# A change to a kernel

A Trainium2 kernel in Tile for eight cores. Each change is traced through the code before it is run; then its result is given, and at the end why.

## The inputs

From the reference program:

~~~python
kernel_name = 'mk_flamingo_gated_d1_seqx_r4_f24a72'
~~~

The reference program's inputs, by name, type and shape, before any split over the cores:

~~~text
x: bfloat16 [32, 128, 512]
ctx_1024: bfloat16 [32, 128, 256]
fside_BxSx2_0: bfloat16 [32, 128, 2]
g_xattn: bfloat16 [1]
g_ffn: bfloat16 [1]
L0_xattn_Wq: bfloat16 [512, 512]
L0_xattn_Wkv: bfloat16 [256, 1024]
L0_xattn_Wout: bfloat16 [512, 512]
L0_xattn_bout: bfloat16 [512]
L0_ffn_w1: bfloat16 [2048, 512]
L0_ffn_b1: bfloat16 [2048]
L0_ffn_ln_g: bfloat16 [2048]
L0_ffn_ln_b: bfloat16 [2048]
L0_ffn_w2: bfloat16 [512, 2048]
L0_ffn_b2: bfloat16 [512]
~~~

## The kernel

This version passes the check below.

~~~python
import math
from contextlib import ExitStack
import ml_dtypes
import numpy as np
import concourse.bass as bass
from concourse import mybir
from concourse.libnrt import (
    PhysicalAddress,
    get_dma_mask_from_physical,
    logical_to_physical_core_id,
)
ALU = mybir.AluOpType
ACT = mybir.ActivationFunctionType
AX = mybir.AxisListType
ET = mybir.EngineType
BF = mybir.dt.bfloat16
F32 = mybir.dt.float32
U16 = mybir.dt.uint16
MAGIC = 12582912.0
EPS = 1e-5
RE = math.sqrt(1.0 + EPS)
SAFE = 240.0**2
ALLC = ("core_a", "core_b", "hbm")
def input_shard_spec():
    return {
        "x": (ALLC, None, None),
        "ctx_1024": (ALLC, None, None),
        "fside_BxSx2_0": (ALLC, None, None),
        "L0_ffn_w1": (ALLC, None),
        "L0_ffn_w2": (None, ALLC),
    }
def _consts():
    ident = np.eye(128, dtype=np.float32)
    perm = np.zeros((128, 128), np.float32)
    blk = np.zeros((128, 4, 32), np.float32)
    small = np.zeros((128, 4), np.float32)
    fq = np.zeros((2, 128), np.float64)
    for m in range(128):
        perm[m ^ 1, m] = -1.0 if m % 2 == 0 else 1.0
        d = m % 16
        fq[d // 8, m] = 10000.0 ** (-((d % 8) // 2) / 4.0) / (2 * math.pi)
        small[m, (m % 32) // 16] = 1.0
        small[m, 2] = 1.570796
        small[m, 3] = MAGIC
        for c in range(4):
            blk[m, c, 8 * c + m // 16] = 1.0
    bf = ml_dtypes.bfloat16
    hi = fq.astype(bf)
    mid = (fq - hi.astype(np.float64)).astype(bf)
    lo = (fq - hi.astype(np.float64) - mid.astype(np.float64)).astype(bf)
    freq = np.stack([hi, mid, lo]).reshape(3, 256)
    big = np.concatenate([ident, perm, blk.reshape(128, 128)], axis=1).astype(bf)
    return big, small, freq
def kernel(tc, ins, outs):
    nc = tc.nc
    V, A, G, T, SP = nc.vector, nc.scalar, nc.gpsimd, nc.tensor, nc.sync
    big, small, freq = _consts()
    big_d = nc.inline_tensor(big, name="cbig")
    small_d = nc.inline_tensor(small, name="csmall")
    freq_d = nc.inline_tensor(freq, name="cfreq")
    out = outs[0]
    groups = [list(range(8))]
    with ExitStack() as es:
        P = es.enter_context(tc.tile_pool(name="p", bufs=1))
        W = es.enter_context(tc.tile_pool(name="w", bufs=2))
        PS = es.enter_context(tc.tile_pool(name="ps", bufs=2, space=bass.MemoryType.PSUM))
        es2 = ExitStack()
        E = es2.enter_context(tc.tile_pool(name="e", bufs=1))
        def st(shape, dt, name):
            return P.tile(shape, dt, name=name)
        def et(shape, dt, name, bufs=1):
            return E.tile(shape, dt, name=name, bufs=bufs)
        cb = st([128, 384], BF, "cb")
        cs = st([128, 4], F32, "cs")
        x_s = st([128, 4, 512], BF, "x_s")
        wo = st([128, 4, 512], BF, "wo")
        gb_b = st([128, 2048], BF, "gb_b")
        bb_b = st([128, 2048], BF, "bb_b")
        b1p = st([128, 2048], BF, "b1p")
        bout_b = st([128, 512], BF, "bout_b")
        b2_b = st([128, 512], BF, "b2_b")
        gates = st([128, 2], BF, "gates")
        fq = et([3, 256], BF, "fq")
        pos3 = et([3, 512, 2], BF, "pos3")
        ctx_s = et([128, 4, 256], BF, "ctx_s")
        wkv = et([128, 2, 1024], BF, "wkv")
        wq = et([128, 4, 512], BF, "wq")
        w1s = et([128, 2, 512], BF, "w1s")
        w2s = et([128, 4, 256], BF, "w2s")
        xv = ins["x"].rearrange("b p f -> p b f")
        SP.dma_start(out=x_s[:, 0:2, :], in_=xv[:, 0:2, :])
        A.dma_start(out=ctx_s[:], in_=ins["ctx_1024"].rearrange("b p f -> p b f"))
        SP.dma_start(out=x_s[:, 2:4, :], in_=xv[:, 2:4, :])
        A.dma_start(out=cb[:], in_=big_d[:, :])
        SP.dma_start(
            out=pos3[:].rearrange("p t a -> p (t a)"),
            in_=ins["fside_BxSx2_0"].rearrange("b s a -> (b s a)").partition_broadcast(3),
        )
        A.dma_start(out=fq[:], in_=freq_d[:, :])
        A.dma_start(out=cs[:], in_=small_d[:, :])
        SP.dma_start(out=wkv[:], in_=ins["L0_xattn_Wkv"].rearrange("(c p) f -> p c f", p=128))
        SP.dma_start(out=wq[:], in_=ins["L0_xattn_Wq"].rearrange("(c p) f -> p c f", p=128))
        SP.dma_start(out=w1s[:], in_=ins["L0_ffn_w1"].rearrange("(c p) f -> p c f", p=128))
        SP.dma_start(out=w2s[:], in_=ins["L0_ffn_w2"].rearrange("(c p) f -> p c f", p=128))
        G.dma_start(out=gates[:, 0:1], in_=ins["g_xattn"][:].partition_broadcast(128))
        G.dma_start(out=gates[:, 1:2], in_=ins["g_ffn"][:].partition_broadcast(128))
        SP.dma_start(out=bout_b[:], in_=ins["L0_xattn_bout"][:].partition_broadcast(128))
        SP.dma_start(out=wo[:], in_=ins["L0_xattn_Wout"].rearrange("(c p) f -> p c f", p=128))
        SP.dma_start(out=b2_b[:], in_=ins["L0_ffn_b2"][:].partition_broadcast(128))
        SP.dma_start(out=gb_b[:], in_=ins["L0_ffn_ln_g"][:].partition_broadcast(128))
        SP.dma_start(out=bb_b[:], in_=ins["L0_ffn_ln_b"][:].partition_broadcast(128))
        ident = cb[:, 0:128]
        perm = cb[:, 128:256]
        wup = et([128, 512], BF, "wup")
        ones_bf = st([128, 128], BF, "ones_bf")
        ones_f = st([128, 128], F32, "ones_f")
        nhalf_c = st([128, 4], F32, "nhalf_c")
        vaug = st([128, 4, 32, 17], BF, "vaug")
        tg = st([128, 2], F32, "tg")
        warm = et([128, 1], F32, "warm")
        tb1 = et([128, 512], F32, "tb1")
        tb2 = st([128, 512], F32, "tb2")
        xb = st([128, 4, 512], F32, "xb")
        ctxT = et([128, 2, 512], BF, "ctxT")
        cosT = et([128, 512], BF, "cosT")
        sinT = et([128, 512], BF, "sinT")
        k_a = et([128, 512], F32, "tk")
        d_a = et([128, 512], F32, "td")
        mv = st([128, 4, 2], F32, "mv")
        rs1 = st([128, 4], F32, "rs1")
        xT = et([128, 4, 512], BF, "xT")
        kT = st([128, 4, 512], BF, "kT")
        qT = st([128, 4, 2, 512], BF, "qT")
        nrm = st([32, 2, 4], F32, "nrm")
        wsum = st([128, 2], F32, "wsum")
        junk = et([128, 1024], BF, "junk")
        wsum_all = st([128, 8, 2], F32, "wsum_all")
        C2 = cosT[:].unsqueeze(1).to_broadcast([128, 2, 512])
        S2 = sinT[:].unsqueeze(1).to_broadcast([128, 2, 512])
        def proj(cp, lhs, rhs, nk):
            ps = PS.tile([128, 2, 512], F32, name="proj", tag="S")
            for j in range(2):
                c = 2 * cp + j
                for kc in range(nk):
                    T.matmul(ps[:, j, :], lhsT=lhs(kc, c), rhs=rhs(kc), start=(kc == 0), stop=(kc == nk - 1))
            raw = et([128, 2, 512], BF, "raw", 2)
            A.copy(raw[:], ps[:])
            sq = et([128, 2, 512], BF, "sq", 4)
            G.tensor_tensor(sq[:], raw[:], raw[:], op=ALU.mult)
            return raw, sq
        def rot(raw):
            tcos = et([128, 2, 512], BF, "tcos", 2)
            tsin = et([128, 2, 512], BF, "tsin", 2)
            V.tensor_tensor(tcos[:], raw[:], C2, op=ALU.mult)
            V.tensor_tensor(tsin[:], raw[:], S2, op=ALU.mult)
            return tcos, tsin
        def rope(cp, ts, is_q):
            for j in range(2):
                c = 2 * cp + j
                pr = PS.tile([128, 512], F32, name="prope", tag="M")
                T.matmul(pr[:], lhsT=ident, rhs=ts[0][:, j, :], start=True, stop=False)
                T.matmul(pr[:], lhsT=perm, rhs=ts[1][:, j, :], start=False, stop=True)
                if is_q:
                    A.activation(qT[:, c, 0, :], pr[:], ACT.Identity, scale=cs[:, 0:1])
                    V.tensor_scalar(qT[:, c, 1, :], pr[:], cs[:, 1:2], None, op0=ALU.mult)
                else:
                    A.copy(kT[:, c, :], pr[:])
        def norms(sqs, i):
            pn = PS.tile([32, 512], F32, name="pnrm", tag="V")
            for c in range(4):
                T.matmul(pn[:], lhsT=cb[:, 256 + 32 * c : 288 + 32 * c], rhs=sqs[c // 2][:, c % 2, :], start=(c == 0), stop=(c == 3))
            V.tensor_reduce(nrm[:, i, :], pn[:].rearrange("p (b t) -> p b t", b=4), axis=AX.X, op=ALU.max)
        def values(b):
            ps = PS.tile([128, 512], F32, name="pvv", tag="M")
            for kc in range(2):
                T.matmul(ps[:], lhsT=ctxT[:, kc, b * 128 : (b + 1) * 128], rhs=wkv[:, kc, 512:1024], start=(kc == 0), stop=(kc == 1))
            A.copy(vaug[:, b, :, 0:16], ps[:].rearrange("p (h d) -> p h d", d=16))
        def stats(b):
            s6 = et([128, 6], F32, "s6", 4)
            V.bn_stats(s6[:], x_s[:, b, :])
            V.bn_aggr(mv[:, b, :], s6[:])
        def kproj(cp):
            return proj(cp, lambda kc, c: wkv[:, kc, c * 128 : (c + 1) * 128], lambda kc: ctxT[:, kc, :], 2)
        def qproj(cp):
            return proj(cp, lambda kc, c: wq[:, kc, c * 128 : (c + 1) * 128], lambda kc: xT[:, kc, :], 4)
        with tc.manual_schedule(engines={ET.PE, ET.DVE, ET.Activation, ET.Pool}):
            V.memset(wup[:], 0.0)
            V.memset(ones_bf[:], 1.0)
            V.memset(ones_f[:], 1.0)
            V.memset(nhalf_c[:], -0.5)
            A.activation(warm[:], nhalf_c[:, 0:1], ACT.Sin)
            G.memset(vaug[:, :, :, 16:17], 1.0)
            G.memset(b1p[:], 0.0)
            SP.dma_start(out=b1p[0:1, :], in_=ins["L0_ffn_b1"][:].unsqueeze(0))
            wu = PS.tile([128, 512], F32, name="wu", tag="M")
            for _ in range(9):
                T.matmul(wu[:], lhsT=ones_bf[:], rhs=wup[:], start=True, stop=True)
            stats(0)
            stats(1)
            for b in range(4):
                tp = PS.tile([128, 2, 128], BF, name="tpc", tag="V")
                for c in range(2):
                    T.transpose(tp[:, c, :], ctx_s[:, b, c * 128 : (c + 1) * 128], ident)
                (A.copy if b % 2 == 0 else V.tensor_copy)(ctxT[:, :, b * 128 : (b + 1) * 128], tp[:])
                if b == 1:
                    stats(2)
                    stats(3)
                    V.tensor_scalar(rs1[:], mv[:, :, 1], EPS, None, op0=ALU.add)
                    G.tensor_tensor(rs1[:], rs1[:], nhalf_c[:], op=ALU.pow)
            pa = PS.tile([128, 512], F32, name="pang", tag="M")
            T.matmul(pa[:], lhsT=fq[:, 0:128], rhs=pos3[:, :, 0], start=True, stop=False)
            T.matmul(pa[:], lhsT=fq[:, 128:256], rhs=pos3[:, :, 1], start=False, stop=True)
            for _ in range(5):
                T.matmul(wu[:], lhsT=ones_bf[:], rhs=wup[:], start=True, stop=True)
            A.activation(k_a[:], pa[:], ACT.Identity, bias=cs[:, 3:4])
            V.scalar_tensor_tensor(d_a[:], k_a[:], MAGIC, pa[:], op0=ALU.subtract, op1=ALU.subtract)
            A.activation(sinT[:], d_a[:], ACT.Sin, scale=-6.283185)
            A.activation(d_a[:], d_a[:], ACT.Abs)
            A.activation(cosT[:], d_a[:], ACT.Sin, scale=-6.283185, bias=cs[:, 2:3])
            k0, sk0 = kproj(0)
            k1, sk1 = kproj(1)
            xns = []
            for b in range(4):
                xn = et([128, 512], BF, "xn", 4)
                V.tensor_scalar(xn[:], x_s[:, b, :], mv[:, b, 0:1], rs1[:, b : b + 1], op0=ALU.subtract, op1=ALU.mult)
                xns.append(xn)
            for b in range(4):
                tp = PS.tile([128, 4, 128], BF, name="tpx", tag="V")
                for c in range(4):
                    T.transpose(tp[:, c, :], xns[b][:, c * 128 : (c + 1) * 128], ident)
                V.tensor_copy(xT[:, :, b * 128 : (b + 1) * 128], tp[:])
                if b % 2:
                    values(b // 2)
            t0 = rot(k0)
            t1 = rot(k1)
            A.activation(junk[:], w2s[:].rearrange("p a b -> p (a b)"), ACT.Abs, accum_out=wsum[:, 1:2])
            V.tensor_reduce(wsum[:, 0:1], w1s[:].rearrange("p a b -> p (a b)"), axis=AX.X, op=ALU.add, apply_absolute_value=True)
            with tc.collective(replica_groups=groups, shared_outs=[wsum_all[:]], sems=1) as cc:
                (recv,) = cc.sems
                inc = cc.remote_dma_broadcast_einops(wsum_all[:], wsum[:], remote_sem=recv, repeat="R p c -> S p R c")
                cc.wait_inc(recv, inc, acquire=[wsum_all[:]])
            q0, sq0 = qproj(0)
            rope(0, t0, False)
            q1, sq1 = qproj(1)
            t0 = rot(q0)
            rope(0, t0, True)
            rope(1, t1, False)
            t1 = rot(q1)
            norms((sk0, sk1), 0)
            rope(1, t1, True)
            norms((sq0, sq1), 1)
            A.activation(tg[:], gates[:], ACT.Tanh)
            values(2)
            values(3)
            nn = st([32, 4], F32, "nn")
            viol = st([32, 4], BF, "viol")
            flag = st([1, 1], mybir.dt.int32, "flag")
            V.tensor_tensor(nn[:], nrm[:, 0, :], nrm[:, 1, :], op=ALU.mult)
            V.tensor_scalar(viol[:], nn[:], SAFE, None, op0=ALU.is_gt)
            pf = PS.tile([1, 4], F32, name="pflag", tag="V")
            T.matmul(pf[:], lhsT=ones_bf[0:32, 0:1], rhs=viol[:], start=True, stop=True)
            V.tensor_reduce(flag[:], pf[:], axis=AX.X, op=ALU.max)
            G.tensor_scalar(tb1[:], bout_b[:], tg[:, 0:1], None, op0=ALU.mult)
            for b in range(4):
                G.tensor_tensor(xb[:, b, :], x_s[:, b, :], tb1[:], op=ALU.add)
        def normalize_heads(po, at):
            for a in range(2):
                pov = po[a][:, 0:272].rearrange("p (h e) -> p h e", e=17)
                rec = W.tile([128, 16], F32, name="rec")
                V.reciprocal(rec[:], pov[:, :, 16])
                V.tensor_tensor(at[:, a], pov[:, :, 0:16], rec[:].unsqueeze(2).to_broadcast([128, 16, 16]), op=ALU.mult)
        def out_proj(at):
            tp = PS.tile([128, 4, 128], BF, name="tpa", tag="M")
            atf = at[:].rearrange("p a h d -> p (a h d)")
            for c in range(4):
                T.transpose(tp[:, c, :], atf[:, c * 128 : (c + 1) * 128], ident)
            aT = W.tile([128, 4, 128], BF, name="aT")
            V.tensor_copy(aT[:], tp[:])
            pr = PS.tile([128, 512], F32, name="pout", tag="M")
            for c in range(4):
                T.matmul(pr[:], lhsT=aT[:, c, :], rhs=wo[:, c, :], start=(c == 0), stop=(c == 3))
            return pr
        def head(c, g, par):
            return c * 8 + g * 2 + par
        rv = nc.values_load(flag[0:1, 0:1], min_val=0, max_val=128)
        with tc.If(rv != 0):
            with tc.For_i(0, 4) as bi:
                tok = bass.ds(bi * 128, 128)
                kb = W.tile([128, 4, 128], BF, name="skb", bufs=1)
                qb = W.tile([128, 4, 2, 128], BF, name="sqb", bufs=1)
                vb = W.tile([128, 32, 17], BF, name="svb", bufs=1)
                V.tensor_copy(kb[:], kT[:, :, tok])
                V.tensor_copy(qb[:], qT[:, :, :, tok])
                V.tensor_copy(vb[:], vaug[:, bass.ds(bi, 1)].rearrange("p o h e -> p (o h) e"))
                po = [PS.tile([128, 512], F32, name="po", tag="V") for _ in range(2)]
                for u in range(4):
                    cp, gp = u // 2, u % 2
                    ps = PS.tile([128, 2, 4, 128], F32, name="sQ", tag="S")
                    for cj in range(2):
                        for par in range(2):
                            for gj in range(2):
                                g, c = 2 * gp + gj, 2 * cp + cj
                                T.matmul(
                                    ps[:, gj, 2 * cj + par, :],
                                    lhsT=qb[32 * g : 32 * g + 32, c, par, :],
                                    rhs=kb[32 * g : 32 * g + 32, c, :],
                                    start=True,
                                    stop=True,
                                )
                    mx = W.tile([128, 2, 4], F32, name="smx")
                    V.tensor_reduce(mx[:], ps[:], axis=AX.X, op=ALU.max)
                    sh = W.tile([128, 2, 4, 128], F32, name="ssh", bufs=1)
                    V.tensor_tensor(sh[:], ps[:], mx[:].unsqueeze(3).to_broadcast([128, 2, 4, 128]), op=ALU.subtract)
                    pq = W.tile([128, 8, 128], BF, name="spq", bufs=1)
                    A.activation(pq[:].rearrange("p a b -> p (a b)"), sh[:].rearrange("p a b c -> p (a b c)"), ACT.Exp, scale=0.25)
                    tq = PS.tile([128, 8, 128], BF, name="stq", tag="M")
                    for i in range(8):
                        T.transpose(tq[:, i, :], pq[:, i, :], ident)
                    pt = W.tile([128, 8, 128], BF, name="spt", bufs=1)
                    V.tensor_copy(pt[:], tq[:])
                    for i in range(8):
                        h = head(2 * cp + (i % 4) // 2, 2 * gp + i // 4, i % 2)
                        T.matmul(
                            po[h // 16][:, (h % 16) * 17 : (h % 16) * 17 + 17],
                            lhsT=pt[:, i, :],
                            rhs=vb[:, h, :],
                            start=True,
                            stop=True,
                        )
                at = W.tile([128, 2, 16, 16], BF, name="at")
                normalize_heads(po, at)
                pr = out_proj(at)
                xbi = xb[:, bass.ds(bi, 1), :].rearrange("p o f -> p (o f)")
                V.scalar_tensor_tensor(xbi, pr[:], tg[:, 0:1], xbi, op0=ALU.mult, op1=ALU.add)
            V.memset(vaug[:, :, :, 0:16], 0.0)
            V.memset(qT[:], 0.0)
        ws2 = st([128, 2], F32, "ws2")
        wmean = st([128, 2], F32, "wmean")
        wm127 = st([128, 2], F32, "wm127")
        winv = st([128, 2], F32, "winv")
        w1m = et([128, 4, 256], BF, "w1m")
        w2m = et([128, 2, 512], BF, "w2m")
        w1g = st([128, 8, 1024], BF, "w1g")
        w2g = st([128, 8, 1024], BF, "w2g")
        def weights_scale():
            V.tensor_reduce(ws2[:], wsum_all[:].rearrange("p r c -> p c r"), axis=AX.X, op=ALU.add)
            pw = PS.tile([128, 2], F32, name="pw", tag="M")
            T.matmul(pw[:], lhsT=ones_f[:], rhs=ws2[:], start=True, stop=True)
            V.tensor_scalar(wmean[:], pw[:], 1.0 / 1048576.0, 1e-5, op0=ALU.mult, op1=ALU.max)
            V.reciprocal(winv[:], wmean[:])
            for op in range(2):
                for i, w in enumerate((w1s, w2s)):
                    wf = w[:].rearrange("p a b -> p (a b)")
                    if op == 0:
                        V.tensor_scalar(wf, wf, winv[:, i : i + 1], 192.0, op0=ALU.mult, op1=ALU.add)
                    else:
                        V.tensor_scalar(wf, wf, 191.0, 193.0, op0=ALU.max, op1=ALU.min)
            G.tensor_scalar(wm127[:], wmean[:], 1.0 / 127.0, None, op0=ALU.mult)
            G.tensor_tensor(wm127[:, 1:2], wm127[:, 1:2], tg[:, 1:2], op=ALU.mult)
        def weights_t():
            tp = PS.tile([128, 4, 256], BF, name="tpw1", tag="M")
            for j in range(2):
                for c in range(4):
                    T.transpose(tp[:, c, j * 128 : (j + 1) * 128], w1s[:, j, c * 128 : (c + 1) * 128], ident)
            V.tensor_scalar(w1m[:], tp[:], 192.0, None, op0=ALU.subtract)
            tp = PS.tile([128, 2, 512], BF, name="tpw2", tag="M")
            for o in range(4):
                for j in range(2):
                    T.transpose(tp[:, j, o * 128 : (o + 1) * 128], w2s[:, o, j * 128 : (j + 1) * 128], ident)
            V.tensor_scalar(w2m[:], tp[:], 192.0, None, op0=ALU.subtract)
        fin = st([128, 4, 512], BF, "fin")
        po_, at_, aT_, x2_, cx_, mv_, f2_, xq_, xqT_, x2b_, pe_ = ({} for _ in range(11))
        rec_ = {}
        h_, sm_, y_, q_, my_, df_, qt_, pm_, aw_, pz_ = ({} for _ in range(10))
        def scores(i):
            b, u = i // 4, i % 4
            tok = slice(b * 128, (b + 1) * 128)
            cp, gp = u // 2, u % 2
            ps = PS.tile([128, 2, 2, 2, 128], F32, name="sS", tag="S")
            for cj in range(2):
                c = 2 * cp + cj
                for gj in range(2):
                    g = 2 * gp + gj
                    T.matmul(
                        ps[:, gj, cj],
                        lhsT=kT[32 * g : 32 * g + 32, c, tok],
                        rhs=qT[32 * g : 32 * g + 32, c, :, tok],
                        start=True,
                        stop=True,
                    )
            pe = W.tile([128, 2, 2, 2, 128], BF, name="pexp", bufs=3)
            A.activation(pe[:].rearrange("p a b c d -> p (a b c d)"), ps[:].rearrange("p a b c d -> p (a b c d)"), ACT.Exp, scale=0.25)
            pe_[i] = pe
        def weighted(i):
            b, u = i // 4, i % 4
            cp, gp = u // 2, u % 2
            if gp == 0:
                po_[b, cp] = PS.tile([128, 512], F32, name="po", tag="V")
            for cj in range(2):
                for gj in range(2):
                    for par in range(2):
                        h = head(2 * cp + cj, 2 * gp + gj, par)
                        T.matmul(
                            po_[b, cp][:, (h % 16) * 17 : (h % 16) * 17 + 17],
                            lhsT=pe_[i][:, gj, cj, par, :],
                            rhs=vaug[:, b, h, :],
                            start=True,
                            stop=True,
                        )
        def norm_rec(b, a):
            rec_[b, a] = W.tile([128, 16], F32, name="rec3", bufs=3)
            V.reciprocal(rec_[b, a][:], po_[b, a][:, 0:272].rearrange("p (h e) -> p h e", e=17)[:, :, 16])
        def norm_at(b, a):
            if a == 0:
                at_[b] = W.tile([128, 2, 16, 16], BF, name="at")
            pov = po_[b, a][:, 0:272].rearrange("p (h e) -> p h e", e=17)
            V.tensor_tensor(at_[b][:, a], pov[:, :, 0:16], rec_[b, a][:].unsqueeze(2).to_broadcast([128, 16, 16]), op=ALU.mult)
        def heads_t(b):
            tp = PS.tile([128, 4, 128], BF, name="tpa", tag="M")
            atf = at_[b][:].rearrange("p a h d -> p (a h d)")
            for c in range(4):
                T.transpose(tp[:, c, :], atf[:, c * 128 : (c + 1) * 128], ident)
            aT_[b] = W.tile([128, 4, 128], BF, name="aT")
            A.copy(aT_[b][:], tp[:])
        def out_res(b, rec_next=None, at_next=None):
            pr = PS.tile([128, 512], F32, name="pout", tag="M")
            for c in range(4):
                T.matmul(pr[:], lhsT=aT_[b][:, c, :], rhs=wo[:, c, :], start=(c == 0), stop=(c == 3))
            x2 = x2_[b] = W.tile([128, 512], F32, name="x2")
            V.scalar_tensor_tensor(x2[:], pr[:], tg[:, 0:1], xb[:, b, :], op0=ALU.mult, op1=ALU.add)
            if rec_next is not None:
                rec_next()
            s6 = W.tile([128, 6], F32, name="s6b")
            mv2 = W.tile([128, 2], F32, name="mv2")
            V.bn_stats(s6[:], x2[:])
            if at_next is not None:
                at_next()
            V.bn_aggr(mv2[:], s6[:])
            f2 = f2_[b] = W.tile([128, 1], F32, name="f2")
            V.tensor_scalar(f2[:], mv2[:, 1:2], EPS * EPS / (1.0 + EPS), None, op0=ALU.add)
            G.tensor_tensor(f2[:], f2[:], nhalf_c[:, 0:1], op=ALU.pow)
            mv_[b] = mv2
            x2b_[b] = W.tile([128, 512], F32, name="x2b", bufs=4)
            G.tensor_tensor(x2b_[b][:], x2[:], tb2[:], op=ALU.add)
        def quant_x(b, rec_next=None, at_next=None):
            f2 = f2_[b]
            cx = W.tile([128, 512], F32, name="cx")
            cn = W.tile([128, 512], F32, name="cn")
            ap = W.tile([128, 1], F32, name="ap")
            an = W.tile([128, 1], F32, name="an")
            am = W.tile([128, 1], F32, name="am")
            V.tensor_scalar(cx[:], x2_[b][:], mv_[b][:, 0:1], -3e38, op0=ALU.subtract, op1=ALU.max, accum_out=ap[:])
            V.tensor_scalar(cn[:], x2_[b][:], mv_[b][:, 0:1], 3e38, op0=ALU.subtract, op1=ALU.min, accum_out=an[:])
            if rec_next is not None:
                rec_next()
            V.scalar_tensor_tensor(am[:], an[:], -1.0, ap[:], op0=ALU.mult, op1=ALU.max)
            mx = W.tile([128, 1], F32, name="mx")
            V.tensor_scalar(mx[:], am[:], f2[:], 1e-5 * RE, op0=ALU.mult, op1=ALU.max)
            if at_next is not None:
                at_next()
            kq = W.tile([128, 1], F32, name="kq")
            V.reciprocal(kq[:], mx[:])
            dq = W.tile([128, 1], F32, name="dq")
            V.tensor_scalar(dq[:], mx[:], wm127[:, 0:1], 1.0 / RE, op0=ALU.mult, op1=ALU.mult)
            V.tensor_scalar(kq[:], kq[:], f2[:], 127.0, op0=ALU.mult, op1=ALU.mult)
            V.tensor_scalar(cx[:], cx[:], kq[:], MAGIC, op0=ALU.mult, op1=ALU.add)
            xq = xq_[b] = W.tile([128, 512], BF, name="xq")
            V.tensor_scalar(xq[:], cx[:], MAGIC, dq[:], op0=ALU.subtract, op1=ALU.mult)
        def x_t(b):
            tp = PS.tile([128, 4, 128], BF, name="tpq", tag="M")
            for c in range(4):
                T.transpose(tp[:, c, :], xq_[b][:, c * 128 : (c + 1) * 128], ident)
            xqT_[b] = W.tile([128, 4, 128], BF, name="xqT", bufs=4)
            A.copy(xqT_[b][:], tp[:])
        def mm1(b, n2):
            pz = pz_[b, n2] = PS.tile([128, 2, 512], F32, name="pz", tag="S")
            for j in range(2):
                n = 2 * n2 + j
                T.matmul(pz[:, j, :], lhsT=ones_bf[:], rhs=b1p[:, n * 512 : (n + 1) * 512], start=True, stop=False)
                for c in range(4):
                    T.matmul(pz[:, j, :], lhsT=xqT_[b][:, c, :], rhs=w1g[:, 2 * n : 2 * n + 2, c * 256 : (c + 1) * 256], start=False, stop=(c == 3))
        def silu(b, n2):
            if n2 == 0:
                h_[b] = F.tile([128, 2048], BF, name="h")
            A.activation(h_[b][:, n2 * 1024 : (n2 + 1) * 1024], pz_[b, n2][:].rearrange("p a b -> p (a b)"), ACT.Silu)
        def gelu(b):
            h = h_[b]
            sm = sm_[b] = F.tile([128, 4], F32, name="sm")
            A.activation(h[:], h[:], ACT.Gelu, accum_out=sm[:, 0:1])
            junk = F.tile([128, 2048], BF, name="junk2", bufs=1)
            A.activation(junk[:], h[:], ACT.Square, accum_out=sm[:, 1:2])
        def ln(b):
            h, sm = h_[b], sm_[b]
            nmu = F.tile([128, 1], F32, name="nmu")
            m2 = F.tile([128, 1], F32, name="m2")
            ve = F.tile([128, 1], F32, name="ve")
            rstd = F.tile([128, 1], F32, name="rstd")
            V.tensor_scalar(nmu[:], sm[:, 0:1], -1.0 / 2048, None, op0=ALU.mult)
            V.tensor_scalar(m2[:], nmu[:], nmu[:], EPS, op0=ALU.mult, op1=ALU.subtract)
            V.scalar_tensor_tensor(ve[:], sm[:, 1:2], 1.0 / 2048, m2[:], op0=ALU.mult, op1=ALU.subtract)
            V.tensor_scalar(ve[:], ve[:], EPS, None, op0=ALU.max)
            G.tensor_tensor(rstd[:], ve[:], nhalf_c[:, 0:1], op=ALU.pow)
            y = y_[b] = F.tile([128, 2048], BF, name="y")
            V.tensor_scalar(y[:], h[:], nmu[:], rstd[:], op0=ALU.add, op1=ALU.mult)
            V.tensor_tensor(y[:], y[:], gb_b[:], op=ALU.mult)
            V.tensor_tensor(y[:], y[:], bb_b[:], op=ALU.add)
        def ymax(b):
            y = y_[b]
            aw = F.tile([128, 2048], BF, name="aw", bufs=1)
            V.tensor_scalar(aw[:].bitcast(U16), y[:].bitcast(U16), 0x7FFF, None, op0=ALU.bitwise_and)
            my_[b] = F.tile([128, 1], F32, name="my")
            V.tensor_scalar(aw[:], aw[:], 1.0, 0.0, op0=ALU.mult, op1=ALU.max, accum_out=my_[b][:])
        def quant_y(b):
            mc = F.tile([128, 1], F32, name="mc")
            V.tensor_scalar(mc[:], my_[b][:], 1e-5 * math.sqrt(EPS), 1.0 / 127.0, op0=ALU.max, op1=ALU.mult)
            S = F.tile([128, 1], F32, name="S")
            V.reciprocal(S[:], mc[:])
            q = q_[b] = F.tile([128, 2048], BF, name="q")
            V.tensor_scalar(q[:], y_[b][:], S[:], None, op0=ALU.mult)
            V.tensor_scalar(q[:], q[:], MAGIC, MAGIC, op0=ALU.add, op1=ALU.subtract)
        def y_rms(b):
            sm = sm_[b]
            junk = F.tile([128, 2048], BF, name="junk2", bufs=1)
            A.activation(junk[:], y_[b][:], ACT.Square, accum_out=sm[:, 2:3])
            rr = F.tile([128, 1], F32, name="rr")
            G.tensor_scalar(rr[:], sm[:, 2:3], 1.0 / 2048, EPS, op0=ALU.mult, op1=ALU.add)
            G.tensor_tensor(rr[:], rr[:], nhalf_c[:, 0:1], op=ALU.pow)
            df = df_[b] = F.tile([128, 1], F32, name="df")
            G.tensor_scalar(df[:], my_[b][:], rr[:], 1e-5, op0=ALU.mult, op1=ALU.max)
            G.tensor_tensor(df[:], df[:], wm127[:, 1:2], op=ALU.mult)
        def y_t(b):
            qt = qt_[b] = F.tile([128, 16, 128], BF, name="qt")
            for hf in range(2):
                tp = PS.tile([128, 8, 128], BF, name="tpy", tag="M")
                for i in range(8):
                    j = 8 * hf + i
                    T.transpose(tp[:, i, :], q_[b][:, j * 128 : (j + 1) * 128], ident)
                (A.copy if hf and b else V.tensor_copy)(qt[:, 8 * hf : 8 * hf + 8, :], tp[:])
        def mm2(b):
            pm = pm_[b] = PS.tile([128, 512], F32, name="pm", tag="V")
            for j in range(16):
                T.matmul(pm[:], lhsT=qt_[b][:, j, :], rhs=w2g[:, j // 2, (j % 2) * 512 : (j % 2) * 512 + 512], start=(j == 0), stop=(j == 15))
        def result(b):
            V.scalar_tensor_tensor(fin[:, b, :], pm_[b][:], df_[b][:], x2b_[b][:], op0=ALU.mult, op1=ALU.add)
        def send(b):
            for arm in tc.SwitchCoreId([ET.Pool, ET.SP], n=128):
                rank = arm.logical % 8
                dst = logical_to_physical_core_id(arm.logical - rank, arm.node_id_4, trn_type="TRN2")
                pa_ = PhysicalAddress.from_phys(dst, node_id=arm.node_id_4)
                if rank == 0:
                    SP.dma_start(out=out[b], in_=fin[:, b, :])
                    n_eng = 0
                    for r in range(1, 8):
                        sp = logical_to_physical_core_id(arm.logical + r, arm.node_id_4, trn_type="TRN2")
                        n_eng += bin(get_dma_mask_from_physical(sp, dst)).count("1")
                    if b == 0:
                        cc.wait_entry_barrier(synchronizes=[land[:]])
                    cc.wait_inc(cc.sems[b], n_eng, acquire=[land[:, :, b, :]])
                    SP.dma_start(
                        out=out.rearrange("(r c) p f -> c p r f", c=4)[b][:, 1:8, :],
                        in_=land[:, :, b, :],
                    )
                else:
                    sp = logical_to_physical_core_id(arm.logical, arm.node_id_4, trn_type="TRN2")
                    cc.remote_dma(
                        land[:, rank - 1, b, :],
                        fin[:, b, :],
                        remote_sem=cc.sems[b],
                        pid=pa_.pnc,
                        routing_id=pa_.rid,
                        dma_engine_mask=get_dma_mask_from_physical(sp, dst),
                    )
        def later(f, *a):
            return lambda: f(*a)
        with tc.manual_schedule(engines={ET.PE, ET.DVE, ET.Activation, ET.Pool}):
            for i in range(3):
                scores(i)
                if i:
                    weighted(i - 1)
                if i == 0:
                    weights_scale()
                    G.tensor_scalar(tb2[:], b2_b[:], tg[:, 1:2], None, op0=ALU.mult)
                if i == 2:
                    weights_t()
                    norm_rec(0, 0)
                    norm_at(0, 0)
            with tc.collective(replica_groups=groups, shared_outs=[w1g[:], w2g[:]], sems=2) as cc:
                r1, r2 = cc.sems
                i1 = cc.remote_dma_broadcast_einops(w1g[:], w1m[:].rearrange("p a b -> p (a b)"), remote_sem=r1, repeat="R p c -> S p R c")
                i2 = cc.remote_dma_broadcast_einops(w2g[:], w2m[:].rearrange("p a b -> p (a b)"), remote_sem=r2, repeat="R p c -> S p R c")
                cc.wait_inc(r1, i1, acquire=[w1g[:]])
                cc.wait_inc(r2, i2, acquire=[w2g[:]])
        es2.close()
        F = es.enter_context(tc.tile_pool(name="f", bufs=2, reuse_waits="tile"))
        land = F.tile([128, 7, 4, 512], BF, name="land", bufs=1)
        with tc.collective(replica_groups=groups, shared_outs=[land[:]], sems=4) as cc:
            with tc.manual_schedule(engines={ET.PE, ET.DVE, ET.Activation, ET.Pool}):
                for i in range(3, 16):
                    scores(i)
                    weighted(i - 1)
                    for b in reversed(range(4)):
                        d = i - 4 * b
                        if d == 2:
                            norm_rec(b, 0)
                            norm_at(b, 0)
                        if d == 4:
                            norm_rec(b, 1)
                            norm_at(b, 1)
                        if d == 5:
                            heads_t(b)
                        if d == 6:
                            out_res(b)
                        if d == 8:
                            quant_x(b)
                        if d == 12:
                            x_t(b)
                weighted(15)
                norm_rec(3, 1)
                norm_at(3, 1)
                x_t(1)
                mm1(0, 0)
                silu(0, 0)
                heads_t(3)
                out_res(3)
                quant_x(2)
                mm1(0, 1)
                silu(0, 1)
                mm1(1, 0)
                x_t(2)
                gelu(0)
                quant_x(3)
                silu(1, 0)
                mm1(1, 1)
                silu(1, 1)
                x_t(3)
                mm1(2, 0)
                silu(2, 0)
                mm1(2, 1)
                silu(2, 1)
                ln(0)
                ymax(0)
                quant_y(0)
                gelu(1)
                y_t(0)
                mm2(0)
                mm1(3, 0)
                mm1(3, 1)
                ln(1)
                y_rms(0)
                ymax(1)
                result(0)
                send(0)
                quant_y(1)
                gelu(2)
                silu(3, 0)
                silu(3, 1)
                y_t(1)
                mm2(1)
                y_rms(1)
                ln(2)
                ymax(2)
                result(1)
                send(1)
                quant_y(2)
                gelu(3)
                y_t(2)
                mm2(2)
                y_rms(2)
                ln(3)
                ymax(3)
                result(2)
                send(2)
                quant_y(3)
                y_t(3)
                y_rms(3)
                mm2(3)
                result(3)
                send(3)
~~~

## The check

Each version is built for the chip and then run in the instruction-level simulator with its race detector on. The run must end, and the outputs must be finite and agree with the reference within bounds. A version can fail by a data race, a semaphore race, a deadlock, NaN or inf, wrong values, a read of memory that it has not written, or a refusal by the build. The simulator fills memory that was never written with NaN and refuses most reads of bytes that still belong to an earlier tile. Tile gives a tile its slot at its first write; tiles of one tag take their slots in the order in which the code first writes them, while other ready work may be reordered; a deadlock over slots is found when the kernel is built.

## Change 1, to the kernel above

~~~diff
--- before.py
+++ after.py
@@ -149,8 +149,8 @@
             G.tensor_tensor(sq[:], raw[:], raw[:], op=ALU.mult)
             return raw, sq
         def rot(raw):
-            tcos = et([128, 2, 512], BF, "tcos", 2)
-            tsin = et([128, 2, 512], BF, "tsin", 2)
+            tcos = et([128, 2, 512], BF, "tcos", 3)
+            tsin = et([128, 2, 512], BF, "tsin", 3)
             V.tensor_tensor(tcos[:], raw[:], C2, op=ALU.mult)
             V.tensor_tensor(tsin[:], raw[:], S2, op=ALU.mult)
             return tcos, tsin
@@ -160,8 +160,11 @@
                 pr = PS.tile([128, 512], F32, name="prope", tag="M")
                 T.matmul(pr[:], lhsT=ident, rhs=ts[0][:, j, :], start=True, stop=False)
                 T.matmul(pr[:], lhsT=perm, rhs=ts[1][:, j, :], start=False, stop=True)
-                if is_q:
+                if is_q and j == 0:
                     A.activation(qT[:, c, 0, :], pr[:], ACT.Identity, scale=cs[:, 0:1])
+                    A.activation(qT[:, c, 1, :], pr[:], ACT.Identity, scale=cs[:, 1:2])
+                elif is_q:
+                    V.tensor_scalar(qT[:, c, 0, :], pr[:], cs[:, 0:1], None, op0=ALU.mult)
                     V.tensor_scalar(qT[:, c, 1, :], pr[:], cs[:, 1:2], None, op0=ALU.mult)
                 else:
                     A.copy(kT[:, c, :], pr[:])
@@ -243,9 +246,9 @@
             rope(0, t0, False)
             q1, sq1 = qproj(1)
             t0 = rot(q0)
-            rope(0, t0, True)
             rope(1, t1, False)
             t1 = rot(q1)
+            rope(0, t0, True)
             norms((sk0, sk1), 0)
             rope(1, t1, True)
             norms((sq0, sq1), 1)
@@ -370,8 +373,7 @@
             V.tensor_scalar(w2m[:], tp[:], 192.0, None, op0=ALU.subtract)
         fin = st([128, 4, 512], BF, "fin")
         po_, at_, aT_, x2_, cx_, mv_, f2_, xq_, xqT_, x2b_, pe_ = ({} for _ in range(11))
-        rec_ = {}
-        h_, sm_, y_, q_, my_, df_, qt_, pm_, aw_, pz_ = ({} for _ in range(10))
+        h_, sm_, y_, q_, my_, df_, qt_, pm_, t_, pz_ = ({} for _ in range(10))
         def scores(i):
             b, u = i // 4, i % 4
             tok = slice(b * 128, (b + 1) * 128)
@@ -407,14 +409,13 @@
                             start=True,
                             stop=True,
                         )
-        def norm_rec(b, a):
-            rec_[b, a] = W.tile([128, 16], F32, name="rec3", bufs=3)
-            V.reciprocal(rec_[b, a][:], po_[b, a][:, 0:272].rearrange("p (h e) -> p h e", e=17)[:, :, 16])
         def norm_at(b, a):
             if a == 0:
                 at_[b] = W.tile([128, 2, 16, 16], BF, name="at")
             pov = po_[b, a][:, 0:272].rearrange("p (h e) -> p h e", e=17)
-            V.tensor_tensor(at_[b][:, a], pov[:, :, 0:16], rec_[b, a][:].unsqueeze(2).to_broadcast([128, 16, 16]), op=ALU.mult)
+            rec = W.tile([128, 16], F32, name="rec3", bufs=3)
+            V.reciprocal(rec[:], pov[:, :, 16])
+            V.tensor_tensor(at_[b][:, a], pov[:, :, 0:16], rec[:].unsqueeze(2).to_broadcast([128, 16, 16]), op=ALU.mult)
         def heads_t(b):
             tp = PS.tile([128, 4, 128], BF, name="tpa", tag="M")
             atf = at_[b][:].rearrange("p a h d -> p (a h d)")
@@ -422,19 +423,15 @@
                 T.transpose(tp[:, c, :], atf[:, c * 128 : (c + 1) * 128], ident)
             aT_[b] = W.tile([128, 4, 128], BF, name="aT")
             A.copy(aT_[b][:], tp[:])
-        def out_res(b, rec_next=None, at_next=None):
+        def out_res(b):
             pr = PS.tile([128, 512], F32, name="pout", tag="M")
             for c in range(4):
                 T.matmul(pr[:], lhsT=aT_[b][:, c, :], rhs=wo[:, c, :], start=(c == 0), stop=(c == 3))
             x2 = x2_[b] = W.tile([128, 512], F32, name="x2")
             V.scalar_tensor_tensor(x2[:], pr[:], tg[:, 0:1], xb[:, b, :], op0=ALU.mult, op1=ALU.add)
-            if rec_next is not None:
-                rec_next()
             s6 = W.tile([128, 6], F32, name="s6b")
             mv2 = W.tile([128, 2], F32, name="mv2")
             V.bn_stats(s6[:], x2[:])
-            if at_next is not None:
-                at_next()
             V.bn_aggr(mv2[:], s6[:])
             f2 = f2_[b] = W.tile([128, 1], F32, name="f2")
             V.tensor_scalar(f2[:], mv2[:, 1:2], EPS * EPS / (1.0 + EPS), None, op0=ALU.add)
@@ -442,28 +439,24 @@
             mv_[b] = mv2
             x2b_[b] = W.tile([128, 512], F32, name="x2b", bufs=4)
             G.tensor_tensor(x2b_[b][:], x2[:], tb2[:], op=ALU.add)
-        def quant_x(b, rec_next=None, at_next=None):
+        def quant_x(b):
             f2 = f2_[b]
             cx = W.tile([128, 512], F32, name="cx")
-            cn = W.tile([128, 512], F32, name="cn")
+            cn = W.tile([128, 512], F32, name="cn", bufs=1)
             ap = W.tile([128, 1], F32, name="ap")
             an = W.tile([128, 1], F32, name="an")
             am = W.tile([128, 1], F32, name="am")
             V.tensor_scalar(cx[:], x2_[b][:], mv_[b][:, 0:1], -3e38, op0=ALU.subtract, op1=ALU.max, accum_out=ap[:])
             V.tensor_scalar(cn[:], x2_[b][:], mv_[b][:, 0:1], 3e38, op0=ALU.subtract, op1=ALU.min, accum_out=an[:])
-            if rec_next is not None:
-                rec_next()
             V.scalar_tensor_tensor(am[:], an[:], -1.0, ap[:], op0=ALU.mult, op1=ALU.max)
             mx = W.tile([128, 1], F32, name="mx")
             V.tensor_scalar(mx[:], am[:], f2[:], 1e-5 * RE, op0=ALU.mult, op1=ALU.max)
-            if at_next is not None:
-                at_next()
             kq = W.tile([128, 1], F32, name="kq")
             V.reciprocal(kq[:], mx[:])
             dq = W.tile([128, 1], F32, name="dq")
-            V.tensor_scalar(dq[:], mx[:], wm127[:, 0:1], 1.0 / RE, op0=ALU.mult, op1=ALU.mult)
+            G.tensor_scalar(dq[:], mx[:], wm127[:, 0:1], 1.0 / RE, op0=ALU.mult, op1=ALU.mult)
             V.tensor_scalar(kq[:], kq[:], f2[:], 127.0, op0=ALU.mult, op1=ALU.mult)
-            V.tensor_scalar(cx[:], cx[:], kq[:], MAGIC, op0=ALU.mult, op1=ALU.add)
+            A.activation(cx[:], cx[:], ACT.Identity, scale=kq[:], bias=cs[:, 3:4])
             xq = xq_[b] = W.tile([128, 512], BF, name="xq")
             V.tensor_scalar(xq[:], cx[:], MAGIC, dq[:], op0=ALU.subtract, op1=ALU.mult)
         def x_t(b):
@@ -483,12 +476,27 @@
             if n2 == 0:
                 h_[b] = F.tile([128, 2048], BF, name="h")
             A.activation(h_[b][:, n2 * 1024 : (n2 + 1) * 1024], pz_[b, n2][:].rearrange("p a b -> p (a b)"), ACT.Silu)
-        def gelu(b):
+        def tanh(b, n2):
+            t_[b, n2] = F.tile([128, 1024], F32, name="th", bufs=1)
+            A.activation(t_[b, n2][:], pz_[b, n2][:].rearrange("p a b -> p (a b)"), ACT.Tanh, scale=0.5)
+        def silu_t(b, n2):
+            if n2 == 0:
+                h_[b] = F.tile([128, 2048], BF, name="h")
+            V.scalar_tensor_tensor(
+                h_[b][:, n2 * 1024 : (n2 + 1) * 1024],
+                t_[b, n2][:],
+                1.0,
+                pz_[b, n2][:].rearrange("p a b -> p (a b)"),
+                op0=ALU.add,
+                op1=ALU.mult,
+            )
+        def gelu(b, scale=1.0):
             h = h_[b]
-            sm = sm_[b] = F.tile([128, 4], F32, name="sm")
-            A.activation(h[:], h[:], ACT.Gelu, accum_out=sm[:, 0:1])
+            sm_[b] = F.tile([128, 4], F32, name="sm")
+            A.activation(h[:], h[:], ACT.Gelu, scale=scale, accum_out=sm_[b][:, 0:1])
+        def h_sq(b):
             junk = F.tile([128, 2048], BF, name="junk2", bufs=1)
-            A.activation(junk[:], h[:], ACT.Square, accum_out=sm[:, 1:2])
+            A.activation(junk[:], h_[b][:], ACT.Square, accum_out=sm_[b][:, 1:2])
         def ln(b):
             h, sm = h_[b], sm_[b]
             nmu = F.tile([128, 1], F32, name="nmu")
@@ -515,15 +523,30 @@
             V.tensor_scalar(mc[:], my_[b][:], 1e-5 * math.sqrt(EPS), 1.0 / 127.0, op0=ALU.max, op1=ALU.mult)
             S = F.tile([128, 1], F32, name="S")
             V.reciprocal(S[:], mc[:])
-            q = q_[b] = F.tile([128, 2048], BF, name="q")
+            q = q_[b] = F.tile([128, 2048], BF, name="q", bufs=1)
             V.tensor_scalar(q[:], y_[b][:], S[:], None, op0=ALU.mult)
             V.tensor_scalar(q[:], q[:], MAGIC, MAGIC, op0=ALU.add, op1=ALU.subtract)
-        def y_rms(b):
+        def y_rms(b, on_act):
             sm = sm_[b]
-            junk = F.tile([128, 2048], BF, name="junk2", bufs=1)
-            A.activation(junk[:], y_[b][:], ACT.Square, accum_out=sm[:, 2:3])
+            if on_act:
+                junk = F.tile([128, 2048], BF, name="junk2", bufs=1)
+                A.activation(junk[:], y_[b][:], ACT.Square, accum_out=sm[:, 2:3])
+                ysum = sm[:, 2:3]
+            else:
+                y2 = F.tile([128, 1024], F32, name="y2", bufs=1)
+                for j in range(4):
+                    yj = y_[b][:, j * 512 : (j + 1) * 512]
+                    dst = y2[:, 0:512] if j == 0 else y2[:, 512:1024]
+                    G.tensor_tensor(dst, yj, yj, op=ALU.mult)
+                    if j:
+                        G.tensor_tensor(y2[:, 0:512], y2[:, 0:512], dst, op=ALU.add)
+                n = 256
+                while n:
+                    G.tensor_tensor(y2[:, 0:n], y2[:, 0:n], y2[:, n : 2 * n], op=ALU.add)
+                    n //= 2
+                ysum = y2[:, 0:1]
             rr = F.tile([128, 1], F32, name="rr")
-            G.tensor_scalar(rr[:], sm[:, 2:3], 1.0 / 2048, EPS, op0=ALU.mult, op1=ALU.add)
+            G.tensor_scalar(rr[:], ysum, 1.0 / 2048, EPS, op0=ALU.mult, op1=ALU.add)
             G.tensor_tensor(rr[:], rr[:], nhalf_c[:, 0:1], op=ALU.pow)
             df = df_[b] = F.tile([128, 1], F32, name="df")
             G.tensor_scalar(df[:], my_[b][:], rr[:], 1e-5, op0=ALU.mult, op1=ALU.max)
@@ -582,7 +605,6 @@
                     G.tensor_scalar(tb2[:], b2_b[:], tg[:, 1:2], None, op0=ALU.mult)
                 if i == 2:
                     weights_t()
-                    norm_rec(0, 0)
                     norm_at(0, 0)
             with tc.collective(replica_groups=groups, shared_outs=[w1g[:], w2g[:]], sems=2) as cc:
                 r1, r2 = cc.sems
@@ -598,13 +620,13 @@
                 for i in range(3, 16):
                     scores(i)
                     weighted(i - 1)
+                    if i in (13, 15):
+                        tanh(0, (i - 13) // 2)
                     for b in reversed(range(4)):
                         d = i - 4 * b
                         if d == 2:
-                            norm_rec(b, 0)
                             norm_at(b, 0)
                         if d == 4:
-                            norm_rec(b, 1)
                             norm_at(b, 1)
                         if d == 5:
                             heads_t(b)
@@ -612,67 +634,71 @@
                             out_res(b)
                         if d == 8:
                             quant_x(b)
-                        if d == 12:
+                        if d == 11:
                             x_t(b)
+                    if i in (12, 14):
+                        mm1(0, (i - 12) // 2)
+                    if i in (13, 15):
+                        silu_t(0, (i - 13) // 2)
                 weighted(15)
-                norm_rec(3, 1)
                 norm_at(3, 1)
-                x_t(1)
-                mm1(0, 0)
-                silu(0, 0)
                 heads_t(3)
+                mm1(1, 0)
+                gelu(0, 0.5)
                 out_res(3)
                 quant_x(2)
-                mm1(0, 1)
-                silu(0, 1)
-                mm1(1, 0)
+                h_sq(0)
+                mm1(1, 1)
+                tanh(1, 0)
+                silu_t(1, 0)
                 x_t(2)
-                gelu(0)
+                ln(0)
+                tanh(1, 1)
                 quant_x(3)
-                silu(1, 0)
-                mm1(1, 1)
-                silu(1, 1)
+                silu_t(1, 1)
+                mm1(2, 0)
                 x_t(3)
-                mm1(2, 0)
-                silu(2, 0)
-                mm1(2, 1)
-                silu(2, 1)
-                ln(0)
+                gelu(1, 0.5)
                 ymax(0)
                 quant_y(0)
-                gelu(1)
+                h_sq(1)
+                mm1(2, 1)
+                silu(2, 0)
+                silu(2, 1)
+                mm1(3, 0)
+                mm1(3, 1)
+                silu(3, 0)
+                silu(3, 1)
+                y_rms(0, False)
+                ln(1)
                 y_t(0)
                 mm2(0)
-                mm1(3, 0)
-                mm1(3, 1)
-                ln(1)
-                y_rms(0)
                 ymax(1)
+                quant_y(1)
+                gelu(2)
+                h_sq(2)
+                y_rms(1, False)
                 result(0)
                 send(0)
-                quant_y(1)
-                gelu(2)
-                silu(3, 0)
-                silu(3, 1)
                 y_t(1)
+                gelu(3)
+                h_sq(3)
                 mm2(1)
-                y_rms(1)
                 ln(2)
                 ymax(2)
                 result(1)
                 send(1)
                 quant_y(2)
-                gelu(3)
+                y_rms(2, True)
                 y_t(2)
                 mm2(2)
-                y_rms(2)
                 ln(3)
                 ymax(3)
                 result(2)
                 send(2)
                 quant_y(3)
                 y_t(3)
-                y_rms(3)
+                y_rms(3, True)
                 mm2(3)
                 result(3)
                 send(3)
~~~

### Trace

1. Hunks in order.
- `rot`: tags `tcos`, `tsin` go from 2 to 3 slots of 2048 bytes.
- `rope`: for q, j=0 has both halves of `qT` on ScalarE, j=1 both on VectorE.
- Phase 1: `rope(0, t0, True)` moves after `rope(1, t1, False)` and `rot(q1)`.
- `norm_rec` and `rec_` go; the reciprocal sits in `norm_at`. `aw_` becomes `t_`.
- The hooks in `out_res` and `quant_x` go; `cn` has 1 slot; `dq` moves to GpSimd; the MAGIC add moves to ScalarE.
- New `tanh`, `silu_t`, `h_sq`; `gelu` takes a scale; `q` has 1 slot; `y_rms` has a GpSimd path with `y2`.
- Loop and tail reordered: `x_t` at d=11, `mm1(0, ·)` inside the loop, tags S, M, V, `th`, `h`.

2. Ropes. `tcos` first writes: k0, k1, q0, q1. The fourth reuses k0's slot, whose readers are in `rope(0, t0, False)`, earlier. `t0` then names q0's pair and is still that at `rope(0, t0, True)`. With cp=0, c=0 and c=1 each get halves 0 and 1 with `cs[:, 0:1]` and `cs[:, 1:2]`; cp=1 gives c=2 and c=3. All of `qT` is written. Each `pr` is now read by one engine only, so the bank question does not arise.

3. Names. Does any remaining line use `rec_`, `norm_rec` or `aw_`? `aw` in `ymax` is a local; every `norm_rec` call is in a removed line. The local `rec` is written by `V.reciprocal(rec[:], pov[:, :, 16])` before the product reads it.

4. Space after E closes, in bytes per partition, padded to 32.
- P: seven tiles of 4096 = 28672; `bout_b`, `b2_b` 2048; `xb`, `qT` 16384; `w1g`, `w2g` 32768; `vaug` 4352; `tb2` 2048; `cb`, `ones_bf`, `ones_f` 1536; small 544. Sum 88352.
- W: `rec`, `smx` 192; `at`, `aT` 4096; `skb`, `sqb`, `svb` 4160; `ssh`, `spq`, `spt` 8192; `pexp` 6144; `x2` 4096; `x2b` 8192; `cx` 4096; `cn` 2048; `xq` 2048; `xqT` 4096; small 768. Sum 48128.
- F: `land` 28672; `h`, `y`, `qt` 24576; `junk2`, `aw`, `q`, `th`, `y2` 20480; small 640. Sum 74368.

Total 210848. The Trainium skill's SBUF page gives 224 minus 16 KiB, about 208 KiB, so about 2,000 bytes remain. E sums to about 67200, so P+W+E is near 203700 and also fits.

5. S slots: does a `pz` in the loop block the scores? First writes run s12, pz(0,0), s13, s14, pz(0,1), s15, pz(1,0), pz(1,1), pz(2,0), pz(2,1), pz(3,0), pz(3,1); each needs the tile two before it. s14 needs pz(0,0), last read by `silu_t(0, 0)` at the end of i=13, before `scores(14)`. pz(1,0) needs pz(0,1), read at i=15. pz(2,0) needs `silu_t(1, 0)`, pz(2,1) needs `silu_t(1, 1)`, pz(3,0) and pz(3,1) need `silu(2, ·)`. All are earlier lines.

6. Operands of `mm1(0, 0)` at i=12. `xqT_[0]` comes from `x_t(0)` at i=11, from `quant_x(0)` at i=8. `mm1(1, 0)` needs `x_t(1)`, i=15. `w1g` sits behind `cc.wait_inc(r1, i1, acquire=[w1g[:]])` of the previous block. Block 2: `out_res(2)` at i=14, `quant_x(2)` after the loop, then `x_t(2)`. x2 slots: `x2_[3]` follows `quant_x(1)` at i=12.

7. The tanh path. `th` has one slot; `tanh(0, 1)` at i=15 follows `silu_t(0, 0)` at i=13, and `tanh(1, 1)` follows `silu_t(1, 0)`. `silu_t` computes (tanh(z/2)+1)·z, which is 2·silu(z); `gelu(0, 0.5)` and `gelu(1, 0.5)` halve it, blocks 2 and 3 use `silu` with scale 1. Its operands are one PSUM and one SBUF tensor, within the PSUM page's limit of one PSUM input. ScalarE and VectorE both read the bank, but `silu_t` reads `th`, so it waits for the tanh.

8. `h` slots. h0 is first written at i=13. h2 at `silu(2, 0)` needs `gelu(0)`, `h_sq(0)`, `ln(0)`: earlier. h3 at `silu(3, 0)` needs h1, whose last reader `ln(1)` stands later in the code. Does this close a cycle? ScalarE stalls at `silu(3, 0)`. VectorE ahead of `ln(1)` has `ymax(0)` and `quant_y(0)`, which need y0 only. `ln(1)` needs `gelu(1, 0.5)` and `h_sq(1)`, both before `silu(2, 0)` on ScalarE, and a `pow` on GpSimd behind `y_rms(0, False)`, which needs y0 and `my_[0]`. None of them needs a ScalarE instruction from `silu(3, 0)` on, nor TensorE's later work. The stall ends; no cycle.

9. Other slots of F.
- `q` one slot: `quant_y(1)` follows `y_t(0)`, `quant_y(2)` follows `y_t(1)`, `quant_y(3)` follows `y_t(2)`.
- `sm`: `gelu(2)` follows `ln(0)`; `gelu(3)` follows `ln(1)`.
- `y`: `ln(2)` follows `y_rms(0, False)`, `ln(3)` follows `y_rms(1, False)`.
- `df`: `y_rms(2, True)` follows `result(0)`, `y_rms(3, True)` follows `result(1)`; each `result` follows its own `y_rms`.
- V: pm2 follows `result(0)`, pm3 `result(1)`. M: tpy follows the copies of `x_t(2)` and `x_t(3)`.

The F tiles overlay E, and every E accessor precedes them in the code.

10. `y2`. j=0 writes columns 0–511; j=1..3 write 512–1023, then add. n=256 adds 256–511, a middle n=16 adds 16–31, n=1 adds column 1, n=0 ends. All columns read were written. Each in-place output coincides exactly with input 0. Partitions stay within their Q7 core, and all operands are SBUF fp32 or bf16, legal for GpSimd.

11. `quant_x`. ScalarE gets cx·kq+MAGIC, scale and bias being [128,1] SBUF pointers; `kq` is complete after the line above. The skill's ScalarE page gives this as one fused rounding, so at most a tie moves a quantised integer. VectorE's `xq` waits for it, and ScalarE's earlier work does not wait on `xq`. `dq` on GpSimd reads `mx` and `wm127`, both written. `cn` is only written, so one slot suffices.

12. Weighing. No fault was found. The riskiest access is the first write of h3 by `silu(3, 0)` ahead of `ln(1)`; it is closed by `h_sq(1)` standing before `silu(2, 0)`, which lets `ln(1)` run. Next is the margin of about 2,000 bytes, which an unprinted reservation could consume. The forecast is that the version passes.

Verdict before the run: it passes the check (chance of passing: 86 in 100).

### Result

The version passed the check.

## Why change 1 passed

A near version deadlocked:

~~~text
concourse.bass_interp.DeadlockException: Deadlock detected!
Tile sS_1008 (needed by I-1009, InstMatmult from kernel.py::386) is waiting for a slot of tag 'S' of pool 'ps' (bufs=2); all of that tag's slots are held by pz_961, pz_997.
If the tiles on a line above must be live at the same time, raise bufs= for their tag or give some of them another tag.
Core 0, ins I-1010, InstMatmult from kernel.py::386 deadlocked waiting for instruction I-1009, InstMatmult from kernel.py::386 to start in instruction I-1010
Core 0, ins I-1011, InstMatmult from kernel.py::386 deadlocked waiting for instruction I-1009, InstMatmult from kernel.py::386 to start in instruction I-1011
[cut]
~~~

From that version to this one:

~~~diff
--- before.py
+++ after.py
@@ -621,6 +621,6 @@
                     scores(i)
                     weighted(i - 1)
-                    if i in (13, 14):
-                        tanh(0, i - 13)
+                    if i in (13, 15):
+                        tanh(0, (i - 13) // 2)
                     for b in reversed(range(4)):
                         d = i - 4 * b
@@ -637,8 +637,8 @@
                         if d == 11:
                             x_t(b)
-                    if i in (12, 13):
-                        mm1(0, i - 12)
-                    if i in (14, 15):
-                        silu_t(0, i - 14)
+                    if i in (12, 14):
+                        mm1(0, (i - 12) // 2)
+                    if i in (13, 15):
+                        silu_t(0, (i - 13) // 2)
                 weighted(15)
                 norm_at(3, 1)
~~~

The weakest place is tag `S` of pool `ps`, two slots shared by the score tiles and the `pz` tiles. A `pz` stays live from `mm1` until `silu_t`, so two live ones leave none for `scores`.

The passing order keeps one `pz` live in the loop: `if i in (12, 14):` issues `mm1(0, 0)` and `mm1(0, 1)`, and `if i in (13, 15):` reads each a trip later. `silu_t(0, 0)` precedes `scores(14)` in the code, and nothing queued before it needs `scores(14)`.

The near version had `if i in (12, 13):` for `mm1` and `if i in (14, 15):` for `silu_t`. Both `pz` tiles were then live at `scores(14)`, and the message says so: `sS_1008` waits while all slots are held by `pz_961, pz_997`; these are `pz(0,0)` and `pz(0,1)`, the only `pz` tiles written before the last `scores`. At i=14 VectorE must first run `norm_at(3, 0)`, which needs `weighted(13)`, behind `scores(14)` on TensorE in the manual schedule. `silu_t(0, 0)`, which would free a slot, stands behind that `norm_at`. The cycle is closed.

The rule comes from the message and the code: a slot wait is safe only if the releasing read can run without the waiting instruction. Tile found this while building, so nothing reached a chip.

The trace in hindsight. The forecast was right. Step 5 decided it: `silu_t(0, 0)` "at the end of i=13, before `scores(14)`" is the point that separates the two versions.

Step 5 is false in "each needs the tile two before it" and so in "s14 needs pz(0,0)" and in "pz(1,0) needs pz(0,1)", which can take the slot of s15. By that rule the near version's `pz(0,1)` would have waited for `pz(0,0)`, yet the message shows two `pz` tiles holding both slots. Any free slot serves, so s14 can take s13's after its Exp. The conclusion stands. Step 5 also left out the VectorE work ahead of `silu_t`.

The recounted sums, 88352, 48128, 74368 and 210848, hold. The pass settles the margin of about 2,000 bytes and the h3 wait of step 8.

To carry over. When a longer-lived PSUM tile is interleaved into a rotating tag, count the tiles live at each first write, and check that the read freeing a slot is not queued, on its in-order engine, behind work that needs the waiting instruction.
